# A change to a kernel

A Trainium2 kernel in Tile for eight cores. Each change is traced through the code before it is run; then its result is given, and at the end why.

## The inputs

From the reference program:

~~~python
kernel_name = 'mk_xattn_ffn_d1_seqx_r2_e29240'
~~~

The reference program's inputs, by name, type and shape, before any split over the cores:

~~~text
x: bfloat16 [16, 224, 512]
ctx_1024: bfloat16 [16, 750, 512]
L0_xattn_Wq: bfloat16 [512, 512]
L0_xattn_bq: bfloat16 [512]
L0_xattn_Wk: bfloat16 [512, 512]
L0_xattn_bk: bfloat16 [512]
L0_xattn_Wv: bfloat16 [512, 512]
L0_xattn_bv: bfloat16 [512]
L0_xattn_Wo: bfloat16 [512, 512]
L0_xattn_bo: bfloat16 [512]
L0_ffn_w_gate: bfloat16 [1408, 512]
L0_ffn_w_up: bfloat16 [1408, 512]
L0_ffn_w_down: bfloat16 [512, 1408]
~~~

## The kernel

This version passes the check below.

~~~python
import math
from contextlib import ExitStack
from concourse import bass, mybir
from concourse.masks import make_identity
from concourse.kernels.custom_comms.mesh import tile_mesh_allgather_device
BF = mybir.dt.bfloat16
F32 = mybir.dt.float32
I16 = mybir.dt.int16
I32 = mybir.dt.int32
A = mybir.AluOpType
AF = mybir.ActivationFunctionType
AX = mybir.AxisListType
NB, SQ, SK, D = 2, 224, 750, 512
TP = 112
KP = 125
NKT = 6
I = 1408
IH = 704
GROUPS = [list(range(8))]
SLOT = I + 6 * 128
LOOK = 3
SAFE = 2.0 ** 60
def input_shard_spec():
    all8 = ("core_a", "core_b", "hbm")
    quad = ("core_a", "core_b")
    return {
        "x": (all8, None, None),
        "ctx_1024": (all8, None, None),
        "L0_ffn_w_gate": ("hbm", quad),
        "L0_ffn_w_up": ("hbm", quad),
        "L0_ffn_w_down": (quad, "hbm"),
    }
def bcast(ap, n):
    return ap.unsqueeze(2).broadcast_to([ap.shape[0], ap.shape[1], n])
def kernel(tc, ins, outs):
    nc = tc.nc
    out = outs[0]
    PS = bass.MemoryType.PSUM
    with ExitStack() as stack:
        open_pool = lambda **k: stack.enter_context(tc.tile_pool(**k))
        cp = open_pool(name="const", bufs=1)
        wp = open_pool(name="work", bufs=2)
        psS = open_pool(name="pS", bufs=2, space=PS)
        psA = open_pool(name="pA", bufs=1, space=PS)
        psG = open_pool(name="pG", bufs=3, space=PS)
        early = ExitStack()
        ep = early.enter_context(tc.tile_pool(name="early", bufs=1))
        wnat = {}
        ctx = [ep.tile([KP, NKT, D], BF, name=f"ctx{b}") for b in range(NB)]
        xs = [cp.tile([TP, 2, D], BF, name=f"xin{b}") for b in range(NB)]
        def load_w(name, eng):
            t = ep.tile([128, 4, D], BF, name=f"nat_{name}")
            eng.dma_start(out=t[:], in_=ins[f"L0_xattn_{name}"][:, :].rearrange("(o p) c -> p o c", p=128))
            wnat[name] = t
        cview = [ins["ctx_1024"][b].rearrange("(t p) d -> p t d", p=KP) for b in range(NB)]
        xview = [ins["x"][b].rearrange("(t p) d -> p t d", p=TP) for b in range(NB)]
        for t in range(0, NKT, 2):
            nc.sync.dma_start(out=ctx[0][:, t:t + 2, :], in_=cview[0][:, t:t + 2, :])
        nc.scalar.dma_start(out=xs[0][:], in_=xview[0])
        load_w("Wk", nc.scalar)
        load_w("Wq", nc.sync)
        bias_nat = cp.tile([16, 128], BF, name="bias_nat")
        for i, n in enumerate(("bq", "bk", "bv", "bo")):
            nc.gpsimd.dma_start(
                out=bias_nat[4 * i:4 * i + 4, :], in_=ins[f"L0_xattn_{n}"].rearrange("(o p) -> o p", p=128)
            )
        bo_row = cp.tile([1, D], BF, name="bo_row")
        nc.gpsimd.dma_start(out=bo_row[:], in_=ins["L0_xattn_bo"].rearrange("(o p) -> o p", o=1))
        load_w("Wv", nc.sync)
        W = ep.tile([128, I + IH], BF, name="Wffn")
        wg, wu, wd = ins["L0_ffn_w_gate"], ins["L0_ffn_w_up"], ins["L0_ffn_w_down"]
        Wgu = W[:, 0:I].rearrange("p (t c) -> p t c", c=128)
        nc.sync.dma_start(out=Wgu[:, 0:5, :], in_=wg[0:640, :].rearrange("(t p) c -> p t c", p=128))
        nc.sync.dma_start(out=Wgu[0:64, 5, :], in_=wg[640:704, :])
        nc.sync.dma_start(out=Wgu[64:128, 5, :], in_=wu[0:64, :])
        nc.sync.dma_start(out=Wgu[:, 6:11, :], in_=wu[64:704, :].rearrange("(t p) c -> p t c", p=128))
        nc.sync.dma_start(out=W[:, I:I + IH], in_=wd[:, :])
        nc.sync.dma_start(out=ctx[1][:], in_=cview[1])
        nc.sync.dma_start(out=xs[1][:], in_=xview[1])
        load_w("Wo", nc.sync)
        ident = cp.tile([128, 128], BF, name="ident")
        make_identity(nc, ident[:])
        ones = cp.tile([128, 32], BF, name="ones")
        nc.vector.memset(ones[:], 1.0)
        ones_row = cp.tile([1, 128], BF, name="ones_row")
        nc.vector.memset(ones_row[:], 1.0)
        ones_f = cp.tile([128, 1], F32, name="ones_f")
        nc.vector.memset(ones_f[:], 1.0)
        mhalf = cp.tile([128, 2], F32, name="mhalf")
        nc.vector.memset(mhalf[:], -0.5)
        def evac(o, i, eng):
            if eng == "v":
                nc.vector.tensor_copy(o, i)
            else:
                nc.scalar.copy(o, i)
        WT = {}
        def transpose_w(name, pairs, eng):
            if name not in WT:
                WT[name] = cp.tile([128, 4, D], BF, name=f"T_{name}")
            t = WT[name]
            for o in pairs:
                ps = psG.tile([128, 4, 2, 128], BF, name="g")
                for o2 in range(2):
                    for c in range(4):
                        nc.tensor.transpose(ps[:, c, o2, :], wnat[name][:, o + o2, c * 128:(c + 1) * 128], ident[:])
                evac(t[:, :, o * 128:(o + 2) * 128], ps[:].rearrange("p c o k -> p c (o k)"), eng)
        ctxT = cp.tile([128, 4, NB * SK], BF, name="ctxT")
        def transpose_ctx(b, t, eng):
            ps = psG.tile([128, 4, 2, 128], BF, name="g")
            for t2 in range(2):
                for c in range(4):
                    nc.tensor.transpose(ps[:, c, t2, :KP], ctx[b][:, t + t2, c * 128:(c + 1) * 128], ident[:KP, :KP])
            evac(
                ctxT[:, :, b * SK + t * KP: b * SK + (t + 2) * KP].rearrange("p c (t k) -> p c t k", k=KP),
                ps[:, :, :, :KP], eng,
            )
        def layernorm(src, dst, n):
            st = wp.tile([TP, n, 6], F32, name="ln_st")
            mv = wp.tile([TP, n, 2], F32, name="ln_mv")
            rs = wp.tile([TP, n], F32, name="ln_rs")
            nm = wp.tile([TP, n], F32, name="ln_nm")
            for t in range(n):
                nc.vector.bn_stats(st[:, t, :], src(t))
                nc.vector.bn_aggr(mv[:, t, :], st[:, t, :])
            nc.vector.tensor_scalar(rs[:], mv[:, :, 1], 1e-5, None, A.add)
            nc.gpsimd.tensor_tensor(rs[:], rs[:], mhalf[:TP, :n], A.pow)
            nc.vector.scalar_tensor_tensor(nm[:], mv[:, :, 0], -1.0, rs[:], A.mult, A.mult)
            for t in range(n):
                nc.scalar.activation(dst(t), src(t), AF.Identity, bias=nm[:, t:t + 1], scale=rs[:, t:t + 1])
        QT = cp.tile([128, 4, NB * SQ], BF, name="QT")
        KT = cp.tile([128, 4, NB * SK], BF, name="KT")
        V = cp.tile([KP, NB * NKT, D], BF, name="V")
        biasT = cp.tile([128, 16], F32, name="biasT")
        xnT = {}
        def norm_x(b, eng):
            xn = wp.tile([TP, 2, D], BF, name="xn")
            layernorm(lambda t: xs[b][:, t, :], lambda t: xn[:, t, :], 2)
            ps = psG.tile([128, 4, 2, TP], BF, name="g")
            for t in range(2):
                for c in range(4):
                    nc.tensor.transpose(ps[:, c, t, :], xn[:, t, c * 128:(c + 1) * 128], ident[:TP, :TP])
            xnT[b] = wp.tile([128, 4, 2 * TP], BF, name="xnT")
            evac(xnT[b][:], ps[:].rearrange("p c t k -> p c (t k)"), eng)
        def biased(o, i, bias, eng):
            if eng == "a":
                nc.scalar.activation(o, i, AF.Identity, bias=bias)
            else:
                nc.vector.tensor_scalar(o, i, bias, None, A.add)
        def proj_q(b, os, eng):
            for o in os:
                pq = psG.tile([128, SQ], F32, name="g")
                for c in range(4):
                    nc.tensor.matmul(pq[:], WT["Wq"][:, c, o * 128:(o + 1) * 128], xnT[b][:, c, :], start=(c == 0), stop=(c == 3))
                biased(QT[:, o, b * SQ:(b + 1) * SQ], pq[:], biasT[:, o:o + 1], eng)
        def proj_k(b, o, eng):
            for n in range(2):
                s = b * SK + n * 375
                pk = psG.tile([128, 375], F32, name="g")
                for c in range(4):
                    nc.tensor.matmul(pk[:], WT["Wk"][:, c, o * 128:(o + 1) * 128], ctxT[:, c, s:s + 375], start=(c == 0), stop=(c == 3))
                biased(KT[:, o, s:s + 375], pk[:], biasT[:, 4 + o:5 + o], eng)
        def proj_v(b, t, eng):
            i = b * NKT + t
            pv = psG.tile([KP, D], F32, name="g")
            for c in range(4):
                nc.tensor.matmul(pv[:], ctxT[:, c, i * KP:(i + 1) * KP], WT["Wv"][:, c, :], start=(c == 0), stop=(c == 3))
            evac(V[:, i, :], pv[:], eng)
        nblk = (I + IH) // 16
        every = cp.tile([128, 8, SLOT], BF, name="every")
        w_am = ep.tile([128, nblk], F32, name="w_am")
        w_sc = ep.tile([128, nblk], F32, name="w_sc")
        w_rs = ep.tile([128, nblk], F32, name="w_rs")
        Wfq = ep.tile([128, I + IH], BF, name="W_q")
        Wb = W[:, :].rearrange("p (b k) -> p b k", k=16)
        def quant_weights(j):
            n3 = 44
            sl = slice(j * n3, (j + 1) * n3)
            am, sc, rs = w_am[:, sl], w_sc[:, sl], w_rs[:, sl]
            nc.vector.tensor_reduce(am, Wb[:, sl, :], AX.X, A.max, apply_absolute_value=True)
            nc.vector.tensor_scalar(sc, am, 1.0 / 6.0, 1e-12, A.mult, A.max)
            nc.vector.reciprocal(rs, sc)
            nc.vector.tensor_scalar(rs, rs, 1.0 - 2.0 ** -20, None, A.mult)
            v = ep.tile([128, n3, 16], F32, name="w_v")
            e = ep.tile([128, n3, 16], F32, name="w_e")
            nc.gpsimd.tensor_tensor(v[:], Wb[:, sl, :], bcast(rs, 16), A.mult)
            nc.vector.tensor_scalar(e[:].bitcast(I32), v[:].bitcast(I32), 0x7F800000, None, A.bitwise_and)
            nc.gpsimd.tensor_scalar(e[:], e[:], 1.0, 1.5 * 2.0 ** 22, A.max, A.mult)
            nc.gpsimd.tensor_tensor(v[:], v[:], e[:], A.add)
            nc.gpsimd.tensor_tensor(v[:], v[:], e[:], A.subtract)
            nc.gpsimd.tensor_tensor(
                Wfq[:, j * 704:(j + 1) * 704].rearrange("p (b k) -> p b k", k=16), v[:], bcast(sc, 16), A.mult
            )
        def share_weights():
            send = ep.tile([128, SLOT], BF, name="send")
            nc.gpsimd.memset(send[:, I + 5 * 128:], 0.0)
            for t0 in range(0, 16, 8):
                ps = psG.tile([128, 8, 128], BF, name="g")
                for t in range(8):
                    nc.tensor.transpose(ps[:, t, :], Wfq[:, (t0 + t) * 128:(t0 + t + 1) * 128], ident[:])
                evac(send[:, t0 * 128:(t0 + 8) * 128], ps[:].rearrange("p t k -> p (t k)"), "v")
            ps = psG.tile([64, 128], BF, name="g")
            nc.tensor.transpose(ps[:], Wfq[:, 2048:2112], ident[:])
            evac(send[0:64, 2048:2176], ps[:], "v")
            tile_mesh_allgather_device(tc, every[:], send[:], "R p f -> S p R f", replica_groups=GROUPS)
        OT = cp.tile([128, 4, NB * SQ], BF, name="OT")
        chk = cp.tile([128, 8], F32, name="chk")
        sscale = 1.0 / math.sqrt(32.0)
        units = [(b, o, kp) for b in range(NB) for o in range(4) for kp in range(3)]
        ptiles = {}
        avt = {}
        def emit_s(u):
            b, o, kp = units[u]
            ptiles[u] = []
            for pr in range(2):
                s = psS.tile([128, 2, D], F32, name="s")
                for kk in range(2):
                    kt = b * NKT + 2 * kp + kk
                    for j in range(2):
                        h = 2 * pr + j
                        nc.tensor.matmul(
                            s[:KP, j, kk * SQ:(kk + 1) * SQ],
                            KT[32 * h:32 * h + 32, o, kt * KP:(kt + 1) * KP],
                            QT[32 * h:32 * h + 32, o, b * SQ:(b + 1) * SQ],
                            start=True, stop=True,
                        )
                p = wp.tile([KP, 2, 2, SQ], BF, name="P", bufs=2 * LOOK + 3)
                nc.scalar.activation(
                    p[:].rearrange("p j k q -> p j (k q)"), s[:KP, :, 0:2 * SQ], AF.Exp, scale=sscale
                )
                ptiles[u].append(p)
        def emit_av(u):
            b, o, kp = units[u]
            if kp == 0:
                avt[b, o] = psA.tile([128, 2, SQ], F32, name="av")
            av = avt[b, o]
            P = ptiles.pop(u)
            for kk in range(2):
                kt = 2 * kp + kk
                for which in range(2):
                    for h in range(4):
                        col = (o * 4 + h) * 32
                        lhsT = V[:, b * NKT + kt, col:col + 32] if which == 0 else ones[:KP, :]
                        nc.tensor.matmul(
                            av[32 * h:32 * h + 32, which, :], lhsT, P[h // 2][:, h % 2, kk, :],
                            start=(kt == 0 and which == 0), stop=(kt == NKT - 1), skip_group_check=True,
                        )
            if kp == 2:
                rec = wp.tile([128, SQ], F32, name="rec")
                scr = wp.tile([128, SQ], F32, name="scr", bufs=1)
                nc.vector.reciprocal(rec[:], av[:, 1, :])
                nc.vector.tensor_tensor(OT[:, o, b * SQ:(b + 1) * SQ], av[:, 0, :], rec[:], A.mult)
                nc.vector.tensor_tensor_reduce(
                    scr[:], av[:, 1, :], rec[:], 1.0, 0.0, A.add, A.max, chk[:, 4 * b + o:4 * b + o + 1]
                )
        flag = cp.tile([1, 1], I32, name="flag")
        def emit_flag():
            good = wp.tile([128, 8], F32, name="good", bufs=1)
            gsum = wp.tile([128, 1], F32, name="gsum", bufs=1)
            nc.vector.tensor_scalar(good[:], chk[:], SAFE, None, A.is_lt)
            nc.vector.tensor_reduce(gsum[:], good[:], AX.X, A.add)
            pf = psG.tile([1, 1], F32, name="g")
            nc.tensor.matmul(pf[:], gsum[:], ones_f[:], start=True, stop=True)
            nc.vector.tensor_copy(flag[:], pf[:])
        def safe_attention(sp):
            for b in range(NB):
                with tc.For_i(0, 4, 1) as o:
                    kst = sp.tile([128, SK], BF, name="kst")
                    qst = sp.tile([128, SQ], BF, name="qst")
                    vst = sp.tile([KP, NKT, 128], BF, name="vst")
                    nc.vector.tensor_copy(kst[:], KT[:, bass.ds(o, 1), b * SK:(b + 1) * SK].rearrange("p a c -> p (a c)"))
                    nc.vector.tensor_copy(qst[:], QT[:, bass.ds(o, 1), b * SQ:(b + 1) * SQ].rearrange("p a c -> p (a c)"))
                    nc.vector.tensor_copy(vst[:], V[:, b * NKT:(b + 1) * NKT, bass.ds(o * 128, 128)])
                    po = psA.tile([128, SQ], F32, name="av")
                    for h in range(4):
                        r = slice(32 * h, 32 * h + 32)
                        for t in range(2):
                            s = psS.tile([TP, 2, D], F32, name="s")
                            for n in range(2):
                                nc.tensor.matmul(
                                    s[:, n, 0:375], qst[r, t * TP:(t + 1) * TP], kst[r, n * 375:(n + 1) * 375],
                                    start=True, stop=True,
                                )
                            mx = sp.tile([TP, 1], F32, name="mx")
                            nc.vector.tensor_reduce(mx[:], s[:, :, 0:375], AX.XY, A.max)
                            nc.vector.tensor_scalar(mx[:], mx[:], -sscale, None, A.mult)
                            p = sp.tile([TP, SK], BF, name="p")
                            sm = sp.tile([TP, 1], F32, name="sm")
                            nc.scalar.activation(
                                p[:].rearrange("p (n c) -> p n c", n=2), s[:, :, 0:375], AF.Exp,
                                bias=mx[:], scale=sscale, accum_out=sm[:],
                            )
                            nc.vector.reciprocal(sm[:], sm[:])
                            nc.vector.tensor_scalar(p[:], p[:], sm[:], None, A.mult)
                            pt = psG.tile([KP, NKT, 128], BF, name="g")
                            for k in range(NKT):
                                nc.tensor.transpose(pt[:, k, :TP], p[:, k * KP:(k + 1) * KP], ident[:TP, :TP])
                            pT = sp.tile([KP, NKT, TP], BF, name="pT")
                            nc.vector.tensor_copy(pT[:], pt[:, :, :TP])
                            for k in range(NKT):
                                nc.tensor.matmul(
                                    po[r, t * TP:(t + 1) * TP], vst[:, k, r], pT[:, k, :],
                                    start=(k == 0), stop=(k == NKT - 1), skip_group_check=True,
                                )
                    nc.vector.tensor_copy(OT[:, bass.ds(o, 1), b * SQ:(b + 1) * SQ].rearrange("p a c -> p (a c)"), po[:])
        cvec = cp.tile([TP, D], F32, name="cvec")
        def bias_const():
            pc = psG.tile([TP, D], F32, name="g")
            bvr = wp.tile([128, 4, TP], BF, name="bvr", bufs=1)
            nc.gpsimd.tensor_copy(bvr[:], bcast(biasT[:, 8:12], TP))
            for c in range(4):
                nc.tensor.matmul(pc[:], bvr[:, c, :], WT["Wo"][:, c, :], start=(c == 0), stop=False)
            nc.tensor.matmul(pc[:], ones_row[:, :TP], bo_row[:], start=False, stop=True)
            evac(cvec[:], pc[:], "v")
        def quant(src, dst, nb, q_on_pool=True):
            n = nb * 16
            v3 = lambda t: t.rearrange("p (b k) -> p b k", k=16)
            am = wp.tile([TP, nb], F32, name="q_am", bufs=3)
            sc = wp.tile([TP, nb], F32, name="q_sc", bufs=3)
            rs = wp.tile([TP, nb], F32, name="q_rs", bufs=3)
            v = wp.tile([TP, n], BF, name="q_v", bufs=3)
            e = wp.tile([TP, n], BF, name="q_e", bufs=3)
            nc.vector.tensor_reduce(am[:], v3(src), AX.X, A.max, apply_absolute_value=True)
            nc.vector.tensor_scalar(sc[:], am[:], 1.0 / 6.0, 1e-12, A.mult, A.max)
            nc.vector.reciprocal(rs[:], sc[:])
            nc.gpsimd.tensor_tensor(v3(v[:]), v3(src), bcast(rs[:], 16), A.mult)
            nc.vector.tensor_scalar(e[:].bitcast(I16), v[:].bitcast(I16), 0x7F80, None, A.bitwise_and)
            nc.vector.tensor_scalar(e[:], e[:], 1.0, 96.0, A.max, A.mult)
            nc.vector.tensor_tensor(v[:], v[:], e[:], A.add)
            nc.vector.tensor_tensor(v[:], v[:], e[:], A.subtract)
            eng = nc.gpsimd if q_on_pool else nc.vector
            eng.tensor_tensor(v3(dst), v3(v[:]), bcast(sc[:], 16), A.mult)
        x1 = cp.tile([TP, 4, D], F32, name="x1")
        xqT = cp.tile([128, 4, 4 * TP], BF, name="xqT")
        def wo_ln(b):
            xn2 = wp.tile([TP, 2, D], BF, name="xn")
            xq = wp.tile([TP, 2, D], BF, name="xq")
            for t in range(2):
                g = 2 * b + t
                nc.gpsimd.tensor_tensor(x1[:, g, :], xs[b][:, t, :], cvec[:], A.add)
                po = psG.tile([TP, D], F32, name="g")
                for c in range(4):
                    nc.tensor.matmul(po[:], OT[:, c, g * TP:(g + 1) * TP], WT["Wo"][:, c, :], start=(c == 0), stop=(c == 3))
                nc.vector.tensor_tensor(x1[:, g, :], po[:], x1[:, g, :], A.add)
            layernorm(lambda t: x1[:, 2 * b + t, :], lambda t: xn2[:, t, :], 2)
            for t in range(2):
                quant(xn2[:, t, :], xq[:, t, :], 32)
            ps = psG.tile([128, 4, 2, TP], BF, name="g")
            for t in range(2):
                for c in range(4):
                    nc.tensor.transpose(ps[:, c, t, :], xq[:, t, c * 128:(c + 1) * 128], ident[:TP, :TP])
            evac(xqT[:, :, b * SQ:(b + 1) * SQ], ps[:].rearrange("p c t k -> p c (t k)"), "v")
        def gate_up(g, fp):
            hqT = fp.tile([128, 2, 6, TP], BF, name="hqT", bufs=3)
            for hh in range(2):
                h = fp.tile([TP, IH], BF, name="h")
                hq = fp.tile([TP, IH], BF, name="hq")
                for sub in range(2):
                    pg = psG.tile([TP, 352], F32, name="g")
                    for c in range(4):
                        nc.tensor.matmul(pg[:], xqT[:, c, g * TP:(g + 1) * TP], every[:, 2 * c + hh, sub * 352:(sub + 1) * 352], start=(c == 0), stop=(c == 3))
                    sg = fp.tile([TP, 352], BF, name="sg")
                    nc.scalar.activation(sg[:], pg[:], AF.Silu)
                    pu = psG.tile([TP, 352], F32, name="g")
                    for c in range(4):
                        nc.tensor.matmul(pu[:], xqT[:, c, g * TP:(g + 1) * TP], every[:, 2 * c + hh, IH + sub * 352:IH + (sub + 1) * 352], start=(c == 0), stop=(c == 3))
                    nc.vector.tensor_tensor(h[:, sub * 352:(sub + 1) * 352], pu[:], sg[:], A.mult)
                quant(h[:], hq[:], 44)
                ps = psS.tile([128, 6, TP], BF, name="s")
                for j in range(6):
                    w = 128 if j < 5 else 64
                    nc.tensor.transpose(ps[:w, j, :], hq[:, j * 128:j * 128 + w], ident[:TP, :TP])
                evac(hqT[:, hh, 0:5, :], ps[:, 0:5, :], "a")
                evac(hqT[0:64, hh, 5, :], ps[0:64, 5, :], "a")
            return hqT
        def down(g, hqT, fp):
            pd = psA.tile([TP, D], F32, name="av")
            n = 0
            for hh in range(2):
                for j in range(6):
                    w = 128 if j < 5 else 64
                    rhs = every[:w, :, I + j * 128:I + (j + 1) * 128].rearrange("p (c two) k -> p c two k", two=2)[:, :, hh, :]
                    nc.tensor.matmul(pd[:], hqT[:w, hh, j, :], rhs, start=(n == 0), stop=(n == 11))
                    n += 1
            og = fp.tile([TP, D], BF, name="og", bufs=4)
            nc.vector.tensor_tensor(og[:], pd[:], x1[:, g, :], A.add)
            ga = fp.tile([TP, 8, D], BF, name="ga", bufs=2)
            tile_mesh_allgather_device(tc, ga[:], og[:], "R p f -> S p R f", replica_groups=GROUPS)
            b, t = divmod(g, 2)
            ov = out[:, :, :].rearrange("(r b) (t p) d -> b t p r d", b=2, p=TP)
            nc.sync.dma_start(out=ov[b, t], in_=ga[:])
        pb = psG.tile([128, 16], BF, name="g")
        nc.tensor.transpose(pb[:], bias_nat[:], ident[:16, :16])
        nc.vector.tensor_copy(biasT[:], pb[:])
        transpose_ctx(0, 0, "v")
        transpose_ctx(0, 2, "a")
        norm_x(0, "v")
        transpose_ctx(0, 4, "v")
        transpose_w("Wk", (0,), "a")
        proj_k(0, 0, "v")
        transpose_w("Wq", (0,), "a")
        proj_q(0, (0,), "v")
        emit_s(0)
        emit_s(1)
        emit_s(2)
        transpose_w("Wk", (2,), "v")
        transpose_w("Wq", (2,), "v")
        proj_q(0, (1, 2, 3), "v")
        transpose_w("Wv", (0, 2), "v")
        for t in range(NKT):
            proj_v(0, t, "v")
        proj_k(0, 1, "v")
        fill = {
            1: [lambda: quant_weights(0)],
            2: [lambda: proj_k(0, 2, "v")],
            3: [lambda: transpose_ctx(1, 0, "v"), lambda: quant_weights(1)],
            4: [lambda: transpose_ctx(1, 2, "v"), lambda: proj_k(0, 3, "v")],
            5: [lambda: transpose_ctx(1, 4, "v"), lambda: norm_x(1, "v"), lambda: quant_weights(2)],
            6: [lambda: proj_q(1, range(4), "v")],
            7: [lambda: proj_k(1, 0, "v"), share_weights],
            8: [lambda: proj_v(1, 0, "v"), lambda: proj_v(1, 1, "v")],
            9: [lambda: proj_v(1, 2, "v"), lambda: proj_v(1, 3, "v")],
            10: [lambda: proj_v(1, 4, "v"), lambda: proj_v(1, 5, "v"), lambda: proj_k(1, 1, "v")],
            12: [lambda: transpose_w("Wo", (0, 2), "v")],
            13: [lambda: proj_k(1, 2, "v")],
            14: [bias_const],
            16: [lambda: proj_k(1, 3, "v")],
            18: [lambda: wo_ln(0)],
        }
        for u in range(len(units)):
            if u + LOOK < len(units):
                emit_s(u + LOOK)
            emit_av(u)
            for f in fill.get(u, ()):
                f()
        emit_flag()
        early.close()
        fp = open_pool(name="ffn", bufs=2, reuse_waits="tile")
        ok = nc.values_load(
            flag[0:1, 0:1], min_val=0, max_val=1024,
            skip_runtime_bounds_check_because="the flag is a count of 1024 comparisons and only steers a branch",
        )
        with tc.If(ok < 1024):
            safe_attention(fp)
            wo_ln(0)
        h0 = gate_up(0, fp)
        wo_ln(1)
        h1 = gate_up(1, fp)
        down(0, h0, fp)
        h2 = gate_up(2, fp)
        down(1, h1, fp)
        h3 = gate_up(3, fp)
        down(2, h2, fp)
        down(3, h3, fp)
~~~

## The check

Each version is built for the chip and then run in the instruction-level simulator with its race detector on. The run must end, and the outputs must be finite and agree with the reference within bounds. A version can fail by a data race, a semaphore race, a deadlock, NaN or inf, wrong values, a read of memory that it has not written, or a refusal by the build. The simulator fills memory that was never written with NaN and refuses most reads of bytes that still belong to an earlier tile. Tile gives a tile its slot at its first write; tiles of one tag take their slots in the order in which the code first writes them, while other ready work may be reordered; a deadlock over slots is found when the kernel is built.

## Change 1, to the kernel above

~~~diff
--- before.py
+++ after.py
@@ -48,38 +48,44 @@
         wnat = {}
         ctx = [ep.tile([KP, NKT, D], BF, name=f"ctx{b}") for b in range(NB)]
         xs = [cp.tile([TP, 2, D], BF, name=f"xin{b}") for b in range(NB)]
-        def load_w(name, eng):
-            t = ep.tile([128, 4, D], BF, name=f"nat_{name}")
-            eng.dma_start(out=t[:], in_=ins[f"L0_xattn_{name}"][:, :].rearrange("(o p) c -> p o c", p=128))
-            wnat[name] = t
         cview = [ins["ctx_1024"][b].rearrange("(t p) d -> p t d", p=KP) for b in range(NB)]
         xview = [ins["x"][b].rearrange("(t p) d -> p t d", p=TP) for b in range(NB)]
-        for t in range(0, NKT, 2):
-            nc.sync.dma_start(out=ctx[0][:, t:t + 2, :], in_=cview[0][:, t:t + 2, :])
+        def load_w(name, eng, half):
+            if name not in wnat:
+                wnat[name] = ep.tile([128, 4, D], BF, name=f"nat_{name}")
+            o = slice(2 * half, 2 * half + 2)
+            src = ins[f"L0_xattn_{name}"][:, :].rearrange("(o p) c -> p o c", p=128)
+            eng.dma_start(out=wnat[name][:, o, :], in_=src[:, o, :])
         nc.scalar.dma_start(out=xs[0][:], in_=xview[0])
-        load_w("Wk", nc.scalar)
-        load_w("Wq", nc.sync)
+        nc.sync.dma_start(out=ctx[0][:, 0:2, :], in_=cview[0][:, 0:2, :])
+        nc.sync.dma_start(out=ctx[0][:, 2:4, :], in_=cview[0][:, 2:4, :])
+        load_w("Wk", nc.scalar, 0)
+        nc.sync.dma_start(out=ctx[0][:, 4:6, :], in_=cview[0][:, 4:6, :])
+        load_w("Wq", nc.sync, 0)
+        load_w("Wv", nc.sync, 0)
+        load_w("Wv", nc.sync, 1)
+        W = ep.tile([128, I + IH], BF, name="Wffn")
+        wg, wu, wd = ins["L0_ffn_w_gate"], ins["L0_ffn_w_up"], ins["L0_ffn_w_down"]
+        Wgu = W[:, 0:I].rearrange("p (t c) -> p t c", c=128)
+        nc.sync.dma_start(out=Wgu[:, 0:5, :], in_=wg[0:640, :].rearrange("(t p) c -> p t c", p=128))
+        nc.sync.dma_start(out=Wgu[0:64, 5, :], in_=wg[640:704, :])
+        nc.sync.dma_start(out=Wgu[64:128, 5, :], in_=wu[0:64, :])
+        load_w("Wk", nc.sync, 1)
+        load_w("Wq", nc.sync, 1)
+        nc.sync.dma_start(out=Wgu[:, 6:11, :], in_=wu[64:704, :].rearrange("(t p) c -> p t c", p=128))
+        nc.sync.dma_start(out=W[:, I:I + IH], in_=wd[:, :])
+        nc.sync.dma_start(out=ctx[1][:], in_=cview[1])
+        nc.sync.dma_start(out=xs[1][:], in_=xview[1])
+        load_w("Wo", nc.sync, 0)
+        load_w("Wo", nc.sync, 1)
+        ident = cp.tile([128, 128], BF, name="ident")
+        make_identity(nc, ident[:])
         bias_nat = cp.tile([16, 128], BF, name="bias_nat")
         for i, n in enumerate(("bq", "bk", "bv", "bo")):
             nc.gpsimd.dma_start(
                 out=bias_nat[4 * i:4 * i + 4, :], in_=ins[f"L0_xattn_{n}"].rearrange("(o p) -> o p", p=128)
             )
         bo_row = cp.tile([1, D], BF, name="bo_row")
-        nc.gpsimd.dma_start(out=bo_row[:], in_=ins["L0_xattn_bo"].rearrange("(o p) -> o p", o=1))
-        load_w("Wv", nc.sync)
-        W = ep.tile([128, I + IH], BF, name="Wffn")
-        wg, wu, wd = ins["L0_ffn_w_gate"], ins["L0_ffn_w_up"], ins["L0_ffn_w_down"]
-        Wgu = W[:, 0:I].rearrange("p (t c) -> p t c", c=128)
-        nc.sync.dma_start(out=Wgu[:, 0:5, :], in_=wg[0:640, :].rearrange("(t p) c -> p t c", p=128))
-        nc.sync.dma_start(out=Wgu[0:64, 5, :], in_=wg[640:704, :])
-        nc.sync.dma_start(out=Wgu[64:128, 5, :], in_=wu[0:64, :])
-        nc.sync.dma_start(out=Wgu[:, 6:11, :], in_=wu[64:704, :].rearrange("(t p) c -> p t c", p=128))
-        nc.sync.dma_start(out=W[:, I:I + IH], in_=wd[:, :])
-        nc.sync.dma_start(out=ctx[1][:], in_=cview[1])
-        nc.sync.dma_start(out=xs[1][:], in_=xview[1])
-        load_w("Wo", nc.sync)
-        ident = cp.tile([128, 128], BF, name="ident")
-        make_identity(nc, ident[:])
         ones = cp.tile([128, 32], BF, name="ones")
         nc.vector.memset(ones[:], 1.0)
         ones_row = cp.tile([1, 128], BF, name="ones_row")
@@ -121,9 +127,11 @@
             nm = wp.tile([TP, n], F32, name="ln_nm")
             for t in range(n):
                 nc.vector.bn_stats(st[:, t, :], src(t))
+            for t in range(n):
                 nc.vector.bn_aggr(mv[:, t, :], st[:, t, :])
             nc.vector.tensor_scalar(rs[:], mv[:, :, 1], 1e-5, None, A.add)
             nc.gpsimd.tensor_tensor(rs[:], rs[:], mhalf[:TP, :n], A.pow)
+            yield
             nc.vector.scalar_tensor_tensor(nm[:], mv[:, :, 0], -1.0, rs[:], A.mult, A.mult)
             for t in range(n):
                 nc.scalar.activation(dst(t), src(t), AF.Identity, bias=nm[:, t:t + 1], scale=rs[:, t:t + 1])
@@ -134,7 +142,8 @@
         xnT = {}
         def norm_x(b, eng):
             xn = wp.tile([TP, 2, D], BF, name="xn")
-            layernorm(lambda t: xs[b][:, t, :], lambda t: xn[:, t, :], 2)
+            yield from layernorm(lambda t: xs[b][:, t, :], lambda t: xn[:, t, :], 2)
+            yield
             ps = psG.tile([128, 4, 2, TP], BF, name="g")
             for t in range(2):
                 for c in range(4):
@@ -180,11 +189,11 @@
             nc.vector.tensor_scalar(sc, am, 1.0 / 6.0, 1e-12, A.mult, A.max)
             nc.vector.reciprocal(rs, sc)
             nc.vector.tensor_scalar(rs, rs, 1.0 - 2.0 ** -20, None, A.mult)
-            v = ep.tile([128, n3, 16], F32, name="w_v")
-            e = ep.tile([128, n3, 16], F32, name="w_e")
-            nc.gpsimd.tensor_tensor(v[:], Wb[:, sl, :], bcast(rs, 16), A.mult)
+            v = ep.tile([128, n3, 16], F32, name="w_v", bufs=2)
+            e = ep.tile([128, n3, 16], F32, name="w_e", bufs=2)
+            nc.vector.tensor_tensor(v[:], Wb[:, sl, :], bcast(rs, 16), A.mult)
             nc.vector.tensor_scalar(e[:].bitcast(I32), v[:].bitcast(I32), 0x7F800000, None, A.bitwise_and)
-            nc.gpsimd.tensor_scalar(e[:], e[:], 1.0, 1.5 * 2.0 ** 22, A.max, A.mult)
+            nc.vector.tensor_scalar(e[:], e[:], 1.0, 1.5 * 2.0 ** 22, A.max, A.mult)
             nc.gpsimd.tensor_tensor(v[:], v[:], e[:], A.add)
             nc.gpsimd.tensor_tensor(v[:], v[:], e[:], A.subtract)
             nc.gpsimd.tensor_tensor(
@@ -252,202 +261,262 @@
                 nc.vector.tensor_tensor_reduce(
                     scr[:], av[:, 1, :], rec[:], 1.0, 0.0, A.add, A.max, chk[:, 4 * b + o:4 * b + o + 1]
                 )
-        flag = cp.tile([1, 1], I32, name="flag")
-        def emit_flag():
-            good = wp.tile([128, 8], F32, name="good", bufs=1)
+        flags = [cp.tile([1, 1], I32, name=f"flag{b}") for b in range(NB)]
+        def emit_flag(b):
+            good = wp.tile([128, 4], F32, name="good", bufs=1)
             gsum = wp.tile([128, 1], F32, name="gsum", bufs=1)
-            nc.vector.tensor_scalar(good[:], chk[:], SAFE, None, A.is_lt)
+            nc.vector.tensor_scalar(good[:], chk[:, 4 * b:4 * b + 4], SAFE, None, A.is_lt)
             nc.vector.tensor_reduce(gsum[:], good[:], AX.X, A.add)
             pf = psG.tile([1, 1], F32, name="g")
             nc.tensor.matmul(pf[:], gsum[:], ones_f[:], start=True, stop=True)
-            nc.vector.tensor_copy(flag[:], pf[:])
-        def safe_attention(sp):
-            for b in range(NB):
-                with tc.For_i(0, 4, 1) as o:
-                    kst = sp.tile([128, SK], BF, name="kst")
-                    qst = sp.tile([128, SQ], BF, name="qst")
-                    vst = sp.tile([KP, NKT, 128], BF, name="vst")
-                    nc.vector.tensor_copy(kst[:], KT[:, bass.ds(o, 1), b * SK:(b + 1) * SK].rearrange("p a c -> p (a c)"))
-                    nc.vector.tensor_copy(qst[:], QT[:, bass.ds(o, 1), b * SQ:(b + 1) * SQ].rearrange("p a c -> p (a c)"))
-                    nc.vector.tensor_copy(vst[:], V[:, b * NKT:(b + 1) * NKT, bass.ds(o * 128, 128)])
-                    po = psA.tile([128, SQ], F32, name="av")
-                    for h in range(4):
-                        r = slice(32 * h, 32 * h + 32)
-                        for t in range(2):
-                            s = psS.tile([TP, 2, D], F32, name="s")
-                            for n in range(2):
-                                nc.tensor.matmul(
-                                    s[:, n, 0:375], qst[r, t * TP:(t + 1) * TP], kst[r, n * 375:(n + 1) * 375],
-                                    start=True, stop=True,
-                                )
-                            mx = sp.tile([TP, 1], F32, name="mx")
-                            nc.vector.tensor_reduce(mx[:], s[:, :, 0:375], AX.XY, A.max)
-                            nc.vector.tensor_scalar(mx[:], mx[:], -sscale, None, A.mult)
-                            p = sp.tile([TP, SK], BF, name="p")
-                            sm = sp.tile([TP, 1], F32, name="sm")
-                            nc.scalar.activation(
-                                p[:].rearrange("p (n c) -> p n c", n=2), s[:, :, 0:375], AF.Exp,
-                                bias=mx[:], scale=sscale, accum_out=sm[:],
-                            )
-                            nc.vector.reciprocal(sm[:], sm[:])
-                            nc.vector.tensor_scalar(p[:], p[:], sm[:], None, A.mult)
-                            pt = psG.tile([KP, NKT, 128], BF, name="g")
-                            for k in range(NKT):
-                                nc.tensor.transpose(pt[:, k, :TP], p[:, k * KP:(k + 1) * KP], ident[:TP, :TP])
-                            pT = sp.tile([KP, NKT, TP], BF, name="pT")
-                            nc.vector.tensor_copy(pT[:], pt[:, :, :TP])
-                            for k in range(NKT):
-                                nc.tensor.matmul(
-                                    po[r, t * TP:(t + 1) * TP], vst[:, k, r], pT[:, k, :],
-                                    start=(k == 0), stop=(k == NKT - 1), skip_group_check=True,
-                                )
-                    nc.vector.tensor_copy(OT[:, bass.ds(o, 1), b * SQ:(b + 1) * SQ].rearrange("p a c -> p (a c)"), po[:])
+            nc.vector.tensor_copy(flags[b][:], pf[:])
+        def guard(b, sp):
+            ok = nc.values_load(
+                flags[b][0:1, 0:1], min_val=0, max_val=512,
+                skip_runtime_bounds_check_because="the flag is a count of 512 comparisons and only steers a branch",
+            )
+            with tc.If(ok < 512):
+                safe_attention(b, sp)
+        def safe_attention(b, sp):
+            with tc.For_i(0, 4, 1) as o, tc.For_i(0, 2, 1) as t:
+                kst = sp.tile([128, SK], BF, name="kst", bufs=1)
+                qst = sp.tile([128, TP], BF, name="qst", bufs=1)
+                vst = sp.tile([KP, NKT, 128], BF, name="vst", bufs=1)
+                nc.vector.tensor_copy(kst[:], KT[:, bass.ds(o, 1), b * SK:(b + 1) * SK].rearrange("p a c -> p (a c)"))
+                nc.vector.tensor_copy(
+                    qst[:], QT[:, bass.ds(o, 1), bass.ds(b * SQ + t * TP, TP)].rearrange("p a c -> p (a c)")
+                )
+                nc.vector.tensor_copy(vst[:], V[:, b * NKT:(b + 1) * NKT, bass.ds(o * 128, 128)])
+                po = psA.tile([128, TP], F32, name="av")
+                for h in range(4):
+                    r = slice(32 * h, 32 * h + 32)
+                    s = psS.tile([TP, 2, D], F32, name="s")
+                    for n in range(2):
+                        nc.tensor.matmul(s[:, n, 0:375], qst[r, :], kst[r, n * 375:(n + 1) * 375], start=True, stop=True)
+                    mx = sp.tile([TP, 1], F32, name="mx", bufs=1)
+                    nc.vector.tensor_reduce(mx[:], s[:, :, 0:375], AX.XY, A.max)
+                    nc.vector.tensor_scalar(mx[:], mx[:], -sscale, None, A.mult)
+                    p = sp.tile([TP, SK], BF, name="p", bufs=1)
+                    sm = sp.tile([TP, 1], F32, name="sm", bufs=1)
+                    nc.scalar.activation(
+                        p[:].rearrange("p (n c) -> p n c", n=2), s[:, :, 0:375], AF.Exp,
+                        bias=mx[:], scale=sscale, accum_out=sm[:],
+                    )
+                    nc.vector.reciprocal(sm[:], sm[:])
+                    nc.vector.tensor_scalar(p[:], p[:], sm[:], None, A.mult)
+                    pt = psG.tile([KP, NKT, 128], BF, name="g")
+                    for k in range(NKT):
+                        nc.tensor.transpose(pt[:, k, :TP], p[:, k * KP:(k + 1) * KP], ident[:TP, :TP])
+                    pT = sp.tile([KP, NKT, TP], BF, name="pT", bufs=1)
+                    nc.vector.tensor_copy(pT[:], pt[:, :, :TP])
+                    for k in range(NKT):
+                        nc.tensor.matmul(
+                            po[r, :], vst[:, k, r], pT[:, k, :],
+                            start=(k == 0), stop=(k == NKT - 1), skip_group_check=True,
+                        )
+                nc.vector.tensor_copy(
+                    OT[:, bass.ds(o, 1), bass.ds(b * SQ + t * TP, TP)].rearrange("p a c -> p (a c)"), po[:]
+                )
         cvec = cp.tile([TP, D], F32, name="cvec")
         def bias_const():
             pc = psG.tile([TP, D], F32, name="g")
             bvr = wp.tile([128, 4, TP], BF, name="bvr", bufs=1)
+            nc.gpsimd.dma_start(out=bo_row[:], in_=ins["L0_xattn_bo"].rearrange("(o p) -> o p", o=1))
             nc.gpsimd.tensor_copy(bvr[:], bcast(biasT[:, 8:12], TP))
             for c in range(4):
                 nc.tensor.matmul(pc[:], bvr[:, c, :], WT["Wo"][:, c, :], start=(c == 0), stop=False)
             nc.tensor.matmul(pc[:], ones_row[:, :TP], bo_row[:], start=False, stop=True)
             evac(cvec[:], pc[:], "v")
-        def quant(src, dst, nb, q_on_pool=True):
+        def quant(src, dst, nb, pool=True):
             n = nb * 16
             v3 = lambda t: t.rearrange("p (b k) -> p b k", k=16)
-            am = wp.tile([TP, nb], F32, name="q_am", bufs=3)
-            sc = wp.tile([TP, nb], F32, name="q_sc", bufs=3)
-            rs = wp.tile([TP, nb], F32, name="q_rs", bufs=3)
-            v = wp.tile([TP, n], BF, name="q_v", bufs=3)
-            e = wp.tile([TP, n], BF, name="q_e", bufs=3)
+            eng = nc.gpsimd if pool else nc.vector
+            am = wp.tile([TP, nb], F32, name="q_am", bufs=5)
+            sc = wp.tile([TP, nb], F32, name="q_sc", bufs=5)
+            rs = wp.tile([TP, nb], F32, name="q_rs", bufs=5)
+            v = wp.tile([TP, n], BF, name="q_v", bufs=5)
+            e = wp.tile([TP, n], BF, name="q_e", bufs=5)
             nc.vector.tensor_reduce(am[:], v3(src), AX.X, A.max, apply_absolute_value=True)
             nc.vector.tensor_scalar(sc[:], am[:], 1.0 / 6.0, 1e-12, A.mult, A.max)
             nc.vector.reciprocal(rs[:], sc[:])
-            nc.gpsimd.tensor_tensor(v3(v[:]), v3(src), bcast(rs[:], 16), A.mult)
+            eng.tensor_tensor(v3(v[:]), v3(src), bcast(rs[:], 16), A.mult)
+            yield
             nc.vector.tensor_scalar(e[:].bitcast(I16), v[:].bitcast(I16), 0x7F80, None, A.bitwise_and)
             nc.vector.tensor_scalar(e[:], e[:], 1.0, 96.0, A.max, A.mult)
             nc.vector.tensor_tensor(v[:], v[:], e[:], A.add)
             nc.vector.tensor_tensor(v[:], v[:], e[:], A.subtract)
-            eng = nc.gpsimd if q_on_pool else nc.vector
             eng.tensor_tensor(v3(dst), v3(v[:]), bcast(sc[:], 16), A.mult)
+        def both(*gens):
+            live = list(gens)
+            while live:
+                for g in list(live):
+                    if next(g, "end") == "end":
+                        live.remove(g)
+                if live:
+                    yield
         x1 = cp.tile([TP, 4, D], F32, name="x1")
         xqT = cp.tile([128, 4, 4 * TP], BF, name="xqT")
+        def x_bias(b):
+            for t in range(2):
+                nc.gpsimd.tensor_tensor(x1[:, 2 * b + t, :], xs[b][:, t, :], cvec[:], A.add)
         def wo_ln(b):
             xn2 = wp.tile([TP, 2, D], BF, name="xn")
             xq = wp.tile([TP, 2, D], BF, name="xq")
             for t in range(2):
                 g = 2 * b + t
-                nc.gpsimd.tensor_tensor(x1[:, g, :], xs[b][:, t, :], cvec[:], A.add)
                 po = psG.tile([TP, D], F32, name="g")
                 for c in range(4):
                     nc.tensor.matmul(po[:], OT[:, c, g * TP:(g + 1) * TP], WT["Wo"][:, c, :], start=(c == 0), stop=(c == 3))
                 nc.vector.tensor_tensor(x1[:, g, :], po[:], x1[:, g, :], A.add)
-            layernorm(lambda t: x1[:, 2 * b + t, :], lambda t: xn2[:, t, :], 2)
-            for t in range(2):
-                quant(xn2[:, t, :], xq[:, t, :], 32)
+            yield from layernorm(lambda t: x1[:, 2 * b + t, :], lambda t: xn2[:, t, :], 2)
+            yield
+            yield from both(*[quant(xn2[:, t, :], xq[:, t, :], 32) for t in range(2)])
+            yield
             ps = psG.tile([128, 4, 2, TP], BF, name="g")
             for t in range(2):
                 for c in range(4):
                     nc.tensor.transpose(ps[:, c, t, :], xq[:, t, c * 128:(c + 1) * 128], ident[:TP, :TP])
             evac(xqT[:, :, b * SQ:(b + 1) * SQ], ps[:].rearrange("p c t k -> p c (t k)"), "v")
-        def gate_up(g, fp):
-            hqT = fp.tile([128, 2, 6, TP], BF, name="hqT", bufs=3)
-            for hh in range(2):
-                h = fp.tile([TP, IH], BF, name="h")
-                hq = fp.tile([TP, IH], BF, name="hq")
-                for sub in range(2):
-                    pg = psG.tile([TP, 352], F32, name="g")
-                    for c in range(4):
-                        nc.tensor.matmul(pg[:], xqT[:, c, g * TP:(g + 1) * TP], every[:, 2 * c + hh, sub * 352:(sub + 1) * 352], start=(c == 0), stop=(c == 3))
-                    sg = fp.tile([TP, 352], BF, name="sg")
-                    nc.scalar.activation(sg[:], pg[:], AF.Silu)
-                    pu = psG.tile([TP, 352], F32, name="g")
-                    for c in range(4):
-                        nc.tensor.matmul(pu[:], xqT[:, c, g * TP:(g + 1) * TP], every[:, 2 * c + hh, IH + sub * 352:IH + (sub + 1) * 352], start=(c == 0), stop=(c == 3))
-                    nc.vector.tensor_tensor(h[:, sub * 352:(sub + 1) * 352], pu[:], sg[:], A.mult)
-                quant(h[:], hq[:], 44)
-                ps = psS.tile([128, 6, TP], BF, name="s")
-                for j in range(6):
-                    w = 128 if j < 5 else 64
-                    nc.tensor.transpose(ps[:w, j, :], hq[:, j * 128:j * 128 + w], ident[:TP, :TP])
-                evac(hqT[:, hh, 0:5, :], ps[:, 0:5, :], "a")
-                evac(hqT[0:64, hh, 5, :], ps[0:64, 5, :], "a")
-            return hqT
-        def down(g, hqT, fp):
+        hqT = {}
+        def gate_up(g, hh, fp, pool=True):
+            if hh == 0:
+                hqT[g] = fp.tile([128, 2, 6, TP], BF, name="hqT", bufs=3)
+            h = fp.tile([TP, IH], BF, name="h", bufs=3)
+            hq = fp.tile([TP, IH], BF, name="hq", bufs=3)
+            sg = fp.tile([TP, 2, 352], BF, name="sg")
+            acc = []
+            for base in (0, IH):
+                pg = psS.tile([TP, 2, D], F32, name="s")
+                for c in range(4):
+                    for sub in range(2):
+                        nc.tensor.matmul(
+                            pg[:, sub, 0:352], xqT[:, c, g * TP:(g + 1) * TP],
+                            every[:, 2 * c + hh, base + sub * 352:base + (sub + 1) * 352],
+                            start=(c == 0), stop=(c == 3),
+                        )
+                if base == 0:
+                    nc.scalar.activation(sg[:], pg[:, :, 0:352], AF.Silu)
+                else:
+                    nc.vector.tensor_tensor(h[:].rearrange("p (s c) -> p s c", s=2), pg[:, :, 0:352], sg[:], A.mult)
+            yield from quant(h[:], hq[:], 44, pool)
+            yield
+            ps = psG.tile([128, 6, TP], BF, name="g")
+            for j in range(6):
+                w = 128 if j < 5 else 64
+                nc.tensor.transpose(ps[:w, j, :], hq[:, j * 128:j * 128 + w], ident[:TP, :TP])
+            evac(hqT[g][:, hh, 0:5, :], ps[:, 0:5, :], "a")
+            evac(hqT[g][0:64, hh, 5, :], ps[0:64, 5, :], "a")
+        def down(g, fp):
             pd = psA.tile([TP, D], F32, name="av")
             n = 0
             for hh in range(2):
                 for j in range(6):
                     w = 128 if j < 5 else 64
                     rhs = every[:w, :, I + j * 128:I + (j + 1) * 128].rearrange("p (c two) k -> p c two k", two=2)[:, :, hh, :]
-                    nc.tensor.matmul(pd[:], hqT[:w, hh, j, :], rhs, start=(n == 0), stop=(n == 11))
+                    nc.tensor.matmul(pd[:], hqT[g][:w, hh, j, :], rhs, start=(n == 0), stop=(n == 11))
                     n += 1
-            og = fp.tile([TP, D], BF, name="og", bufs=4)
+            og = fp.tile([TP, D], BF, name="og")
             nc.vector.tensor_tensor(og[:], pd[:], x1[:, g, :], A.add)
-            ga = fp.tile([TP, 8, D], BF, name="ga", bufs=2)
+            ga = fp.tile([TP, 8, D], BF, name="ga")
             tile_mesh_allgather_device(tc, ga[:], og[:], "R p f -> S p R f", replica_groups=GROUPS)
             b, t = divmod(g, 2)
             ov = out[:, :, :].rearrange("(r b) (t p) d -> b t p r d", b=2, p=TP)
             nc.sync.dma_start(out=ov[b, t], in_=ga[:])
+        stack.enter_context(tc.manual_schedule())
+        step = lambda g: next(g, None)
+        n0 = norm_x(0, "v")
+        step(n0)
         pb = psG.tile([128, 16], BF, name="g")
         nc.tensor.transpose(pb[:], bias_nat[:], ident[:16, :16])
+        transpose_ctx(0, 0, "v")
+        step(n0)
         nc.vector.tensor_copy(biasT[:], pb[:])
-        transpose_ctx(0, 0, "v")
         transpose_ctx(0, 2, "a")
-        norm_x(0, "v")
+        step(n0)
         transpose_ctx(0, 4, "v")
         transpose_w("Wk", (0,), "a")
+        transpose_w("Wq", (0,), "v")
         proj_k(0, 0, "v")
-        transpose_w("Wq", (0,), "a")
-        proj_q(0, (0,), "v")
+        proj_q(0, (0,), "a")
         emit_s(0)
+        transpose_w("Wv", (0,), "v")
         emit_s(1)
+        transpose_w("Wv", (2,), "v")
+        proj_v(0, 0, "v")
         emit_s(2)
-        transpose_w("Wk", (2,), "v")
-        transpose_w("Wq", (2,), "v")
-        proj_q(0, (1, 2, 3), "v")
-        transpose_w("Wv", (0, 2), "v")
-        for t in range(NKT):
-            proj_v(0, t, "v")
+        proj_v(0, 1, "v")
         proj_k(0, 1, "v")
+        proj_q(0, (1,), "v")
+        n1 = norm_x(1, "v")
+        w0 = wo_ln(0)
         fill = {
-            1: [lambda: quant_weights(0)],
-            2: [lambda: proj_k(0, 2, "v")],
-            3: [lambda: transpose_ctx(1, 0, "v"), lambda: quant_weights(1)],
-            4: [lambda: transpose_ctx(1, 2, "v"), lambda: proj_k(0, 3, "v")],
-            5: [lambda: transpose_ctx(1, 4, "v"), lambda: norm_x(1, "v"), lambda: quant_weights(2)],
-            6: [lambda: proj_q(1, range(4), "v")],
-            7: [lambda: proj_k(1, 0, "v"), share_weights],
+            0: [lambda: proj_v(0, 2, "v"), lambda: proj_v(0, 3, "v")],
+            1: [lambda: proj_v(0, 4, "v"), lambda: proj_v(0, 5, "v"), lambda: quant_weights(0)],
+            2: [lambda: transpose_w("Wk", (2,), "v"), lambda: transpose_w("Wq", (2,), "v"),
+                lambda: proj_k(0, 2, "v"), lambda: proj_q(0, (2,), "v")],
+            3: [lambda: proj_q(0, (3,), "v"), lambda: transpose_ctx(1, 0, "v"), lambda: quant_weights(1)],
+            4: [lambda: proj_k(0, 3, "v"), lambda: transpose_ctx(1, 2, "v"), lambda: step(n1)],
+            5: [lambda: transpose_ctx(1, 4, "v"), lambda: step(n1), lambda: quant_weights(2)],
+            6: [lambda: step(n1), lambda: proj_q(1, range(2), "v")],
+            7: [lambda: proj_q(1, range(2, 4), "v"), lambda: proj_k(1, 0, "v")],
             8: [lambda: proj_v(1, 0, "v"), lambda: proj_v(1, 1, "v")],
-            9: [lambda: proj_v(1, 2, "v"), lambda: proj_v(1, 3, "v")],
-            10: [lambda: proj_v(1, 4, "v"), lambda: proj_v(1, 5, "v"), lambda: proj_k(1, 1, "v")],
-            12: [lambda: transpose_w("Wo", (0, 2), "v")],
-            13: [lambda: proj_k(1, 2, "v")],
-            14: [bias_const],
-            16: [lambda: proj_k(1, 3, "v")],
-            18: [lambda: wo_ln(0)],
+            9: [lambda: proj_v(1, 2, "v"), share_weights],
+            10: [lambda: proj_v(1, 3, "v"), lambda: proj_v(1, 4, "v")],
+            11: [lambda: proj_v(1, 5, "v"), lambda: proj_k(1, 1, "v")],
+            12: [lambda: transpose_w("Wo", (0, 2), "v"), lambda: emit_flag(0)],
+            13: [bias_const, lambda: x_bias(0), lambda: x_bias(1)],
+            14: [lambda: proj_k(1, 2, "v")],
+            15: [lambda: step(w0)],
+            16: [lambda: proj_k(1, 3, "v"), lambda: step(w0)],
+            18: [lambda: step(w0)],
+            19: [lambda: step(w0)],
+            21: [lambda: step(w0)],
         }
+        fp = None
         for u in range(len(units)):
             if u + LOOK < len(units):
                 emit_s(u + LOOK)
             emit_av(u)
             for f in fill.get(u, ()):
                 f()
-        emit_flag()
-        early.close()
-        fp = open_pool(name="ffn", bufs=2, reuse_waits="tile")
-        ok = nc.values_load(
-            flag[0:1, 0:1], min_val=0, max_val=1024,
-            skip_runtime_bounds_check_because="the flag is a count of 1024 comparisons and only steers a branch",
-        )
-        with tc.If(ok < 1024):
-            safe_attention(fp)
-            wo_ln(0)
-        h0 = gate_up(0, fp)
-        wo_ln(1)
-        h1 = gate_up(1, fp)
-        down(0, h0, fp)
-        h2 = gate_up(2, fp)
-        down(1, h1, fp)
-        h3 = gate_up(3, fp)
-        down(2, h2, fp)
-        down(3, h3, fp)
+            if u == 14:
+                early.close()
+                fp = open_pool(name="ffn", bufs=2, reuse_waits="tile")
+                guard(0, fp)
+        gu = {(g, hh): gate_up(g, hh, fp, pool=(g < 3)) for g in range(4) for hh in range(2)}
+        step(gu[0, 0])
+        emit_flag(1)
+        step(gu[0, 1])
+        step(gu[0, 0])
+        guard(1, fp)
+        w1 = wo_ln(1)
+        step(w1)
+        step(gu[0, 1])
+        step(w1)
+        step(gu[1, 0])
+        step(gu[0, 0])
+        step(w1)
+        step(gu[1, 1])
+        step(gu[0, 1])
+        step(w1)
+        step(gu[1, 0])
+        down(0, fp)
+        step(w1)
+        step(gu[1, 1])
+        step(gu[2, 0])
+        step(gu[1, 0])
+        step(gu[2, 1])
+        step(gu[1, 1])
+        step(gu[2, 0])
+        down(1, fp)
+        step(gu[3, 0])
+        step(gu[2, 1])
+        step(gu[2, 0])
+        step(gu[3, 1])
+        step(gu[3, 0])
+        step(gu[2, 1])
+        down(2, fp)
+        step(gu[3, 1])
+        step(gu[3, 0])
+        step(gu[3, 1])
+        down(3, fp)
~~~

### Trace

1. Hunks in order.
 - Loads: `load_w` takes halves; the `bo_row` DMA moves into `bias_const`.
 - `layernorm`, `norm_x`, `quant`, `wo_ln` and `gate_up` become generators.
 - `quant_weights`: `w_v` and `w_e` get `bufs=2`; two operations move to VectorE.
 - Flag: one per batch, with `guard(b, sp)`.
 - `safe_attention`: one batch, nested loops over o and t, and `bufs=1` tiles.
 - `quant`: five tags go from 3 to 5 buffers.
 - `gate_up`: its accumulators move to psS and its transposes to psG.
 - `down`: `og` drops to 2 buffers.
 - Tail: `tc.manual_schedule()`, a new `fill`, and `early.close()` at u == 14.

2. Does any read of a weight half precede its load? `transpose_w("Wk", (0,))` reads `wnat["Wk"][:, 0:2]`, loaded by `load_w("Wk", nc.scalar, 0)`. Pair 2 is read in fill 2, after `load_w("Wk", nc.sync, 1)`. Wq is alike, and Wv and Wo load both halves. `ident` is made before the first transpose. `bo_row` is loaded in `bias_const` before its matmul. Closed.

3. Are the generators stepped to their ends?
 - `norm_x` yields twice and needs 3 steps. n0 has 3; n1 has fills 4, 5, 6.
 - `wo_ln` yields in layernorm, after it, once in `both` (the second round empties `live`), and after that. It needs 5 steps: w0 has fills 15, 16, 18, 19, 21, and w1 has five calls in the tail.
 - `gate_up` needs 3 steps. gu[0,0] is stepped three times before `down(0)`, as is gu[0,1]; g = 1, 2 and 3 also reach three before their `down`. All complete.

4. Do the attention operands exist in trace order? At u=0, `emit_s(3)` needs o=1: `proj_k(0, 1)` and `proj_q(0, (1,))` precede the loop. At u=3, `emit_s(6)` needs o=2, from fill 2. At u=6, unit 9 needs o=3, from fills 3 and 4. At u=9, unit 12 needs batch 1, o=0, from fills 6 and 7. At u=15, unit 18 needs `proj_k(1, 2)`, fill 14. At u=18, unit 21 needs fill 16. V: `emit_av(1)` reads tiles 2 and 3 from fill 0, `emit_av(2)` reads 4 and 5 from fill 1, and `emit_av(14)` reads batch 1 tiles 4 and 5 from fills 10 and 11. All written first.

5. Does the early guard collide with an open `av`, which has one slot? Units 12 to 14 are (1,0,0..2), so `emit_av(14)` has kp == 2 and reads `av` out before `guard(0, fp)`. Batch 0's `chk` columns 0:4 are written at u = 2, 5, 8, 11, and `emit_flag(0)` is in fill 12. `OT` for batch 0 is repaired before w0's first step at 15. For batch 1, `emit_flag(1)` follows unit 23, and `guard(1)` precedes w1. Closed.

6. Do slots form a cycle in written order? P has 9 slots; four units ahead hold 8. `hqT` has 3: g=3's first write is in gu[3,0]'s third step, after `down(0)`. `h` and `hq` have 3: when gu[1,1] first writes `h`, gu[0,0]'s `h` was last read in its own first step. `quant` tags are finished at second steps, so fewer than 5 are held. No cycle appears.

7. PSUM: psS is 2 x 4096 bytes = 4 banks, psA 1, psG 3: eight in all. In `gate_up`, `pg[:, sub, 0:352]` puts sub 0 and sub 1 in separate 2 KiB banks. Does interleaving their `start` flags lose a partial sum? The Trainium skill's PSUM page limits a first-matmul clear to the bank of the output, so the groups are independent. In `safe_attention`, each h writes its own 32-partition quadrant of `po`, so the four starts are separate also. The moved VectorE operations read and write SBUF and are ordinary elementwise work.

8. Does early SBUF fit? Bytes per partition, const pool: xin 4096, bias_nat 256, bo_row 1024, ident 256, ones and ones_row 320, four WT 16384, ctxT 12000, QT 3584, KT 12000, V 12288, every 34816, OT 3584, cvec 2048, x1 8192, xqT 3584, and about 230 for biasT, chk, flags and small tiles with padding. Sum about 114660.
 Work pool: layernorm 320, xn 4096, xq 4096, xnT 3584, P 9 x 1792 = 16128, rec 1792, scr 896, good and gsum 64, bvr 896, q_am/q_sc/q_rs 15 x 192 = 2880, q_v and q_e 10 x 1408 = 14080. Sum 48832.
 Early pool: ctx 12288, wnat 16384, Wffn 4224, w_am/w_sc/w_rs about 1632, W_q 4224, w_v and w_e 4 x 2816 = 11264, send 4352. Sum 54368.
 Total about 217860.

9. The Trainium skill's SBUF page gives 224 KiB active less 16 KiB of descriptor scratch, about 208 KiB or 212992 bytes. The total is about 4870 over. The padding guess is a few hundred bytes and cannot cover that. Check against the passing version: w_v and w_e at one buffer save 5632, and `quant` at 3 buffers saves 2 x (576 + 2816) = 6784, giving about 205440, which fits. The excess thus comes from these buffer increases.

10. Can the excess be avoided by lifetime? The pools "work" and "const" stay open under "early", so their tags share the partition with it. However, xq and the q_ tags (about 21 KiB) are first written at u=18, after `early.close()` at u=14. If space were claimed only as tags appear, the early peak would be about 196800 and fit. Printed lines do not show which it is.

11. After the close, "ffn": hqT 8064, h and hq 8448, sg 2816, og 2048, ga 16384, safe tiles about 6200, together about 44000. With 163492 below, the total is about 207500, which fits under 212992. The one-buffer safe tiles keep this phase inside the limit.

12. Weighing: data order, generator counts, slots and banks all close. The remaining fault is the space sum of step 8, over the limit if each pool holds all of its tags at once. It would be met at build, before any run. The opposite reading of step 10 would pass, so the forecast of a refusal for lack of SBUF is only moderately firm.

Verdict before the run: the build refuses it (chance of passing: 46 in 100).

### Result

The version was refused by the build.

~~~text
ValueError: Not enough space for pool "early" with 53.09375 kb per partition, max_allocated=0 in MemoryType.SB. There was 48.1875 kb per partition left
Pool allocated at kernel.py:56
~~~

## Trying a fix

Steps 8 and 9 found this. The message's 53.09375 kb for "early" is step 8's 54368 bytes; 48.1875 kb, or 49344 bytes, was left. The shortage is 5024 bytes. Single-buffered `w_v` and `w_e` return 5632; three `q_` buffers would block the four interleaved `quant` calls.

~~~diff
--- before.py
+++ after.py
@@ -190,6 +190,6 @@
             nc.vector.reciprocal(rs, sc)
             nc.vector.tensor_scalar(rs, rs, 1.0 - 2.0 ** -20, None, A.mult)
-            v = ep.tile([128, n3, 16], F32, name="w_v", bufs=2)
-            e = ep.tile([128, n3, 16], F32, name="w_e", bufs=2)
+            v = ep.tile([128, n3, 16], F32, name="w_v")
+            e = ep.tile([128, n3, 16], F32, name="w_e")
             nc.vector.tensor_tensor(v[:], Wb[:, sl, :], bcast(rs, 16), A.mult)
             nc.vector.tensor_scalar(e[:].bitcast(I32), v[:].bitcast(I32), 0x7F800000, None, A.bitwise_and)
~~~

"early" falls to 48736 bytes, 47.59375 kb, under the 48.1875 kb left by 608 bytes. Each `quant_weights` call writes all uses of its tiles before the next begins, so one buffer adds waits but no cycle. "ffn" needs about 43936 bytes and fits the same room. The main risk is a fault hidden until now in `tc.manual_schedule()`, the early `guard`, its nested loops, or `og` with two buffers. Chance of passing: 77 in 100.

The patched version passed the check.

The run confirms that the smaller "early" is placed and that the kernel passes the check; the patched version was not run on a chip. The patch cures the fault and gives up the overlap between successive `quant_weights` calls on `w_v` and `w_e`. That three `q_` buffers would block was not run; by the code, and if `tc.manual_schedule()` keeps the written order, it holds for `q_sc` and `q_v`, not for `q_am`, `q_rs` or `q_e`. Two `q_e` and four `q_v` buffers would also free 5632 bytes.

## Why change 1 failed

The message gives the rule: a pool is placed with all its tags at once, in what the open pools leave. "const" and "work" stay open around "early", so the five `quant` tags keep their full size there, although `quant` first runs after `early.close()`. Before the change, three `quant` buffers and single `w_v` and `w_e` protected these lines. Each of the two increases is larger than the shortage, so taking back either one is enough for the space.

On a chip. The build refuses this version, so no program exists and nothing reaches a chip.

The trace in hindsight. The forecast of a refusal was right, and steps 8 and 9 decided it. The trace's excess of "about 4870" is near the true shortage; the remaining 150 or so bytes are not explained by printed lines.

Step 10 has one false detail: "xq and the q_ tags (about 21 KiB) are first written at u=18". `q_am`, `q_sc`, `q_rs` and `q_v` are, but `q_e` and `xq` are first written after the `yield` in `quant`, in w0's fourth step at u=19.

Step 10's open doubt, whether space is claimed only as tags appear, is settled by the message: the pool is refused as a whole. The pass of the patched version agrees, since "early" then needs 608 bytes less than was left.

To carry over. When a change raises `bufs`, add every tag times its buffers over all pools open together, even tags first written after an inner pool closes. Tags used only in a later phase cost less in a pool opened for that phase.
